# A change to a kernel

A Trainium2 kernel in raw Bass for eight cores. Each change is traced through the code before it is run; then its result is given, and at the end why.

## The inputs

From the reference program:

~~~python
kernel_name = 'mk_macaron_d1_jaxref_4096_70c49c'
~~~

The reference program's inputs, by name, type and shape, before any split over the cores:

~~~text
L0_attn_x: float32 [2, 4096, 4096]
L0_attn_Wq: float32 [4096, 4096]
L0_attn_Wk: float32 [128, 4096]
L0_attn_Wv: float32 [128, 4096]
L0_attn_Wo: float32 [4096, 4096]
L0_ffn_W_base: float32 [4096, 4096]
L0_ffn_b_base: float32 [4096]
L0_ffn_W_router: float32 [8, 4096]
L0_ffn_A: float32 [8, 16, 4096]
L0_ffn_B: float32 [8, 4096, 16]
~~~

## The kernel

This version passes the check below. Parts that the changes do not touch are left out, as marked.

~~~python
import numpy as np
import concourse.bass as bass
import concourse.mybir as mybir
from concourse.bass_utils import run_bass_kernel_spmd
from contextlib import ExitStack
F32 = mybir.dt.float32
BF16 = mybir.dt.bfloat16
AX = mybir.AxisListType
ALU = mybir.AluOpType
ACT = mybir.ActivationFunctionType
D = 4096
NC = 32
H = 32
DH = 128
OWN = 1024
EXT = 1536
NKC = EXT // 128
SCALE = 1.0 / float(np.sqrt(128.0))
EPS = 1e-5
AW = 56784
def resh(ap, shape):
    names = [chr(97 + i) for i in range(len(shape))]
    return ap.rearrange("p (" + " ".join(names) + ") -> p " + " ".join(names),
                        **{n: s for n, s in zip(names, shape)})
class Region:
    def __init__(self, t, off, words):
        self.t, self.off, self.end = t, off, off + words
    def f32(self, words, shape=None):
        o = self.off
        self.off += words
        assert self.off <= self.end, (self.off, self.end)
        ap = self.t[:, o:o + words]
        return resh(ap, shape) if shape else ap
    def bf16(self, n, shape=None):
        ap = self.f32((n + 1) // 2).bitcast(BF16)
        return resh(ap, shape) if shape else ap
    def sub(self, words):
        o = self.off
        self.off += words
        assert self.off <= self.end, (self.off, self.end)
        return Region(self.t, o, words)
    def again(self):
        return Region(self.t, self.off, self.end - self.off)
def program(T):
    nc = bass.Bass("TRN2", target_bir_lowering=False, dynamic_dma_scratch_size=2048)
    dt = lambda n, s, d=F32, k="ExternalInput": nc.dram_tensor(n, s, d, kind=k).ap()
# ... lines 47 to 66 left out
    E = ctx.enter_context
    arena = E(nc.sbuf_tensor("arena", [128, AW], F32))
    PS = E(nc.psum_tensor("PS", [128, 4096], F32))
    bank = lambda b: PS[:, b * 512:(b + 1) * 512]
    bankh = lambda b: PS[:, b * 512:(b + 1) * 512].bitcast(BF16)
    tk = lambda t: slice(t * 512, (t + 1) * 512)
    root = Region(arena, 0, AW)
    cst = root.sub(1488)
    XCR = [root.sub(8192) for _ in range(3)]
    OR = root.sub(16384)
    WR = [root.sub(2048) for _ in range(3)]
    SGR = root.sub(4096)
    KVR = root.sub(4096)
    xc = [r.again().bf16(NC * 512, (NC, 512)) for r in XCR]
# ... lines 81 to 112 left out
    ring4 = [ring_r.again().f32(4096)[:, k * 1024:(k + 1) * 1024] for k in range(4)]
# ... lines 114 to 118 left out
    f1 = dict(ar=f_ar, acc1=accr.f32(1536), acc2=accr.f32(1536))
# ... lines 120 to 133 left out
    OT = OR.again().bf16(2 * H * 512, (2, H, 512))
    x1r = XCR[1].again()
    f2 = dict(ar=x1r.bf16(NC * 136, (NC, 136)), bb=x1r.bf16(D),
              xs=[x1r.f32(512) for _ in range(4)], tmp=[x1r.f32(512) for _ in range(2)],
              hw=x1r.bf16(OWN))
    kv2 = KVR.again()
    f2.update(acc1=kv2.f32(1024), acc2=kv2.f32(1024), sqs=[kv2.f32(512) for _ in range(2)],
              rh=kv2.f32(1024))
    FF = {"f1": f1, "wo": f2, "f2": f2}
# ... lines 143 to 160 left out
    x2s = [up0[:, 4096 + k * 1024:4096 + (k + 1) * 1024] for k in range(4)]
    x2s += [x2v[:, k * 1024:(k + 1) * 1024] for k in range(8)]
    upo = OR.again().f32(8192)
    x2s += [upo[:, k * 1024:(k + 1) * 1024] for k in range(8)]
    xc3 = [xc[0], xc[2]]
    NAMES = ["eye", "cst", "setup", "cast", "rcopy", "pcopy", "hwcopy", "acczero",
             "moments", "sqrt", "normed", "turned", "mturn", "dmul", "hwt", "evac", "acc",
             "mlow", "mrcol", "mhwt", "mk", "mout", "mstat",
             "sq", "meanback", "varback", "ln", "rs1", "tables", "kvhalf", "krope", "vmul", "vdone",
             "mkv", "mvt", "c1v", "c1p", "mq", "rope", "qshift", "qmul", "qadd", "msc", "sig", "mav", "comb", "mtr", "ocopy",
             "c2v", "c2p"]
    NAMES += ["stg%d" % k for k in range(2)] + ["xa%d" % k for k in range(6)] + ["xb%d" % k for k in range(6)]
    NAMES += ["xs%d" % k for k in range(4)] + ["st%d" % k for k in range(4)]
    NAMES += ["rg%d" % k for k in range(8)] + ["ry%d" % k for k in range(20)] + ["cs%d" % k for k in range(2)]
    S = {n: E(nc.semaphore("s_" + n)) for n in NAMES}
    C = {n: 0 for n in NAMES}
    def up(name, key, by=1):
        C[name] += by
        T[name, key] = C[name]
        return S[name], by
    def at(name, key):
        return S[name], T.get((name, key), 1)
    TK, TV, TQ, TO, TF = 32, 33, 34, 66, 98
# ... lines 184 to 188 left out
    HALF = {key: m for m, key in enumerate(halves) if key is not None}
# ... lines 190 to 207 left out
    def half_dst(key):
        k, hf = key
        ch = slice(hf * 16, (hf + 1) * 16)
        if k == "wa":
            return f1["ar"][:, ch, 0:128]
        if k == "wa2":
            return f2["ar"][:, ch, 0:128]
        if k == "bs":
            return resh(f1["bb"], (NC, 128))[:, ch, :]
        if k == "bs2":
            return resh(f2["bb"], (NC, 128))[:, ch, :]
        return wring[k % 3][:, ch, :]
# ... lines 220 to 227 left out
    EV = [("f1",) + p for p in order1] + [("wo",) + p for p in ordero] + [("f2",) + p for p in order2]
    EN = {key: n for n, key in enumerate(EV)}
    MM = [("f1",) + p for p in order1] + [("wo",) + p for p in ordero] + [("f2",) + p for p in prods2]
    MN = {key: n for n, key in enumerate(MM)}
    def bank_of(key):
        base = {"f1": 0, "wo": 96, "f2": 96}[key[0]]
        return (MN[key] - base) % 4
    def before_in_bank(key):
        n = MN[key] - 4
        return MM[n] if n >= 0 and (key[0] != "wo" or n >= 96) else None
    tile_last = {}
    for of in range(32):
        tile_last[of] = ("mk", ("f1", of, 2 if of < 29 else 1))
        tile_last[TO + of] = ("mout", ("wo", of, 1))
        tile_last[TF + of] = ("mk", ("f2", of, 1))
    tile_last[TK] = ("mkv", (1, 0))
    tile_last[TV] = ("mkv", (1, 1))
    for h in range(H):
        tile_last[TQ + h] = ("mq", 2 * h + 1)
    xslot = [4, 5, 1, 2, 0, 1, 2, 0, 1, 2, 0, 3]
    def xhalf(i, n):
        return last_x[n] if i == 11 else xbuf[xslot[i]][:, n * 2048:(n + 1) * 2048]
    x1_seq = [(t, c) for t in (2, 0, 1) for c in range(0, NC, 2)]
    x1_slot = [n % 8 if n < 32 else n % 4 for n in range(48)]
# ... lines 252 to 254 left out
        while nx < 48 and nx - (8 if nx < 36 else 4) <= n:
            x1_after[n].append(nx)
            nx += 1
    x1_of = {}
    for n, (t, c) in enumerate(x1_seq):
        x1_of[(t, c)] = x1_of[(t, c + 1)] = n
    c1 = lambda n: "c1p" if n % 4 == 3 else "c1v"
    MB = {2: (6, 4), 0: (7, 5), 1: (6, 4)}
    x2_seq = [(t, c) for t in range(2) for c in range(0, NC, 2)]
    x2_slot = [n if n < 12 else 12 + (n - 12) % 8 for n in range(32)]
    x2_after, nx = [], 20
    for n in range(32):
        x2_after.append([])
        while nx < 32 and nx - 8 <= n:
            x2_after[n].append(nx)
            nx += 1
    x2_of = {}
    for n, (t, c) in enumerate(x2_seq):
        x2_of[(t, c)] = x2_of[(t, c + 1)] = n
    c2 = lambda n: "c2p" if n % 4 == 3 else "c2v"
    MB2 = {0: (6, 4), 1: (7, 5)}
    NU = 2 * H
    SC_AT = [19, 21, 23, 25, 27, 29]
    SB = [(2,), (3,), (4,), (5,), (0, 1), (6, 7)]
    AV_AT = {14: 0, 16: 1}
    kv_bank = {2: (0, 1), 0: (2, 3), 1: (4, 5)}
    def ext_slot(e):
        return 8 + e if e < 2 else (e - 2 if e < 10 else e)
    def s_col(j, p):
        if 2 <= j <= 5:
            return (j - 2) * 512 + p * 128
        if j < 2:
            return 2048 + j * 256 + p * 128
        return 2560 + (j - 6) * 256 + (p - 2) * 128
    def sc_bank(u, k):
        return 2 + (6 * u + k) % 3
    def sync(sy):
        def half(*key):
            m = HALF[key]
            if m == 11:
                sy.wait_ge(*at("normed", 11))
            elif m >= 2:
                sy.wait_ge(*at("cast", m - 2))
            sy.dma_start(out=stg[m % 2], in_=half_src(key)).then_inc(*up("stg%d" % (m % 2), m, 16))
        def tile(k):
            half(k, 0)
            half(k, 1)
        def landed(*key):
            m = HALF[key]
            sy.wait_ge(*at("stg%d" % (m % 2), m))
        def piece(i):
            k = xslot[i]
            earlier = [j for j in range(i) if xslot[j] == k]
            if earlier:
                sy.wait_ge(*at("normed", earlier[-1]))
            if i == 11:
                sy.wait_ge(*at("cast", HALF[("wa", 1)]))
            sy.dma_start(out=xhalf(i, 0), in_=xp_h[i][:, 0:2048]).then_inc(*up("xa%d" % k, i, 16))
            sy.dma_start(out=xhalf(i, 1), in_=xp_h[i][:, 2048:4096]).then_inc(*up("xb%d" % k, i, 16))
        def come(i):
            sy.wait_ge(*at("xb%d" % xslot[i], i))
        def residual(n):
# ... lines 317 to 320 left out
            if stage == "wo" and n - 96 < 4:
                sy.wait_ge(*at("mq", NU - 1))
            elif n >= 4:
                sy.wait_ge(*at("st%d" % k, n - 4))
# ... lines 325 to 333 left out
            sy.dma_start(out=FF[stage]["xs"][k], in_=src[t, of]).then_inc(*up("xs%d" % k, n, 16))
        def x1_load(n):
            t, c = x1_seq[n]
            k = x1_slot[n]
            earlier = [j for j in range(n) if x1_slot[j] == k]
            if earlier:
                sy.wait_ge(*at(c1(earlier[-1]), earlier[-1]))
            for of in (c, c + 1):
                m = EN["f1", of, t]
                sy.wait_ge(*at("st%d" % (m % 4), m))
            if n < 8:
                sy.wait_ge(*at("hwcopy", ("f1", 2)))
                sy.wait_ge(*at("mturn", (10, 3)))
                sy.wait_ge(*at("normed", 11))
            sy.dma_start(out=resh(ring4[k], (2, 512)), in_=x1h[t, c:c + 2].rearrange("c p n -> p c n")
                         ).then_inc(*up("rg%d" % k, n, 16))
        def x1_loads_behind(first, count):
            for n in range(first, first + count):
                for m in x1_after[n]:
                    x1_load(m)
# ... lines 354 to 405 left out
        def residual1(n):
            if n < 96:
                residual(n)
# ... lines 409 to 423 left out
        x1_loads_behind(26, 3)
        def table(t, j, earlier):
            sy.wait_ge(*at("mk", ("f1", 31, 1)))
            if earlier is not None:
                sy.wait_ge(*at("tables", (earlier, 1)))
            sy.dma_start(out=csr[2 * j], in_=cos_h[t]).then_inc(*up("cs%d" % j, (t, 0), 16))
            sy.dma_start(out=csr[2 * j + 1], in_=sin_h[t]).then_inc(*up("cs%d" % j, (t, 1), 16))
# ... lines 431 to 443 left out
        for n in range(96, 101):
            residual(n)
        def x2_load(n):
            t, c = x2_seq[n]
            k = x2_slot[n]
            if n >= 20:
                sy.wait_ge(*at(c2(n - 8), n - 8))
            for of in (c, c + 1):
                m = EN["wo", of, t]
                sy.wait_ge(*at("st%d" % (m % 4), m))
            if n < 12:
                sy.wait_ge(*at("mtr", NU - 1))
                sy.wait_ge(*at("ocopy", NU - 1))
                sy.wait_ge(*at("comb", (NU - 1, 3)))
                sy.wait_ge(*at("qadd", NU - 1))
                sy.wait_ge(*at("mq", NU - 1))
            else:
                sy.wait_ge(*at("mout", ("wo", 31, 0)))
            sy.dma_start(out=resh(x2s[k], (2, 512)), in_=x2h[t, c:c + 2].rearrange("c p n -> p c n")
                         ).then_inc(*up("ry%d" % k, n, 16))
        def x2_loads_behind(first, count):
            for n in range(first, first + count):
                for m in x2_after[n]:
                    x2_load(m)
        def residualo(n):
            if n < 160:
                residual(n)
# ... lines 471 to 529 left out
    def gpsimd(q):
# ... lines 531 to 535 left out
        def store(stage, of, t, sums=True):
            n = EN[stage, of, t]
            f = FF[stage]
            xs = f["xs"][n % 4]
            dst = {"f1": x1h, "wo": x2h, "f2": out_h}[stage]
            q.wait_ge(*at("evac", n))
            q.dma_start(out=dst[t, of], in_=xs).then_inc(*up("st%d" % (n % 4), n, 16))
            if sums:
                a1 = f["acc1"][:, tk(t)]
                a2 = f["acc2"][:, tk(t)]
                if (stage, t) in last_sum:
                    q.wait_ge(*at("acc", ("a2", last_sum[stage, t])))
                q.tensor_tensor(a1, a1, xs, ALU.add).then_inc(*up("acc", ("a1", n)))
                q.wait_ge(*at("sq", n))
                q.tensor_tensor(a2, a2, f["sqs"][n % 2], ALU.add).then_inc(*up("acc", ("a2", n)))
                last_sum[stage, t] = n
        for of, t in order1[:87]:
            store("f1", of, t)
        def center1(first, count):
            for n in range(first, first + count):
                if n % 4 == 3:
                    t, c = x1_seq[n]
                    q.wait_ge(*at("rg%d" % x1_slot[n], n))
                    q.wait_ge(*at("meanback", ("f1", t)))
                    q.wait_ge(*at("mk", ("f1", 31, t)))
                    q.tensor_tensor(xc[t][:, c:c + 2, :], resh(ring4[x1_slot[n]], (2, 512)),
                                    f1["acc1"][:, tk(t)].unsqueeze(1).broadcast_to([128, 2, 512]),
                                    ALU.subtract).then_inc(*up("c1p", n))
        store("f1", 29, 2, False)
        store("f1", 30, 2, False)
        store("f1", 31, 2, False)
        center1(0, 2)
        store("f1", 29, 0, False)
        center1(2, 5)
        store("f1", 30, 0, False)
        center1(7, 5)
        store("f1", 31, 0, False)
        center1(12, 4)
        store("f1", 29, 1, False)
        center1(16, 5)
        store("f1", 30, 1, False)
        center1(21, 5)
        store("f1", 31, 1, False)
        center1(26, 22)
        for u in range(NU):
            q.wait_ge(*at("qshift", u))
            if u == 0:
                q.wait_ge(*at("tables", (1, 1)))
            q.tensor_tensor(rt2[u % 2], rt2[u % 2], tab[u % 2][1], ALU.mult).then_inc(*up("qmul", u))
            q.wait_ge(*at("qmul", u))
            q.wait_ge(*at("rope", u))
            if u >= 2:
                q.wait_ge(*at("sig", (u - 2, 5)))
            q.tensor_tensor(qrb[u % 2], rt1[u % 2], rt2[u % 2], ALU.add).then_inc(*up("qadd", u))
        q.wait_ge(*at("acczero", "wo"))
        q.drain()
        store("wo", 0, 0)
        store("wo", 0, 1)
        for of in range(1, 29):
            for t in range(2):
                store("wo", of, t)
        def center2(first, count):
            for n in range(first, first + count):
                if n % 4 == 3:
                    t, c = x2_seq[n]
                    q.wait_ge(*at("ry%d" % x2_slot[n], n))
                    q.wait_ge(*at("meanback", ("wo", t)))
                    if n >= 8:
                        q.wait_ge(*at("c2v", 2))
                        q.wait_ge(*at("c2p", 3))
                    if n >= 16:
                        q.wait_ge(*at("c2v", 10))
                        q.wait_ge(*at("c2p", 11))
                    q.tensor_tensor(xc3[t][:, c:c + 2, :], resh(x2s[x2_slot[n]], (2, 512)),
                                    f2["acc1"][:, tk(t)].unsqueeze(1).broadcast_to([128, 2, 512]),
                                    ALU.subtract).then_inc(*up("c2p", n))
        store("wo", 29, 0, False)
        store("wo", 30, 0, False)
        store("wo", 31, 0, False)
        center2(0, 3)
        store("wo", 29, 1, False)
        center2(3, 5)
        store("wo", 30, 1, False)
        center2(8, 5)
        store("wo", 31, 1, False)
        center2(13, 19)
        for of, t in order2:
            store("f2", of, t, False)
        for n in range(220, 224):
            q.wait_ge(*at("st%d" % (n % 4), n))
    def scalar(a):
        def cast(*key, parts=1, behind=None):
# ... lines 628 to 639 left out
        def tile(k, parts=1):
            cast(k, 0, parts=parts)
            cast(k, 1, parts=parts)
        def deviation(i):
            a.wait_ge(*at("moments", i))
            a.activation(std[i % 2], meanvar[i % 2][:, 1:2], ACT.Sqrt, bias=eps4, scale=4.0).then_inc(*up("sqrt", i))
        def turned(i):
            t, p = i // 4, i % 4
            for g in range(4):
                a.wait_ge(*at("mturn", (i, g)))
                a.activation(xc[t][:, 8 * g:8 * g + 8, p * 128:(p + 1) * 128],
                             resh(bankh(6 + g % 2)[:, 0:1024], (8, 128)), ACT.Copy).then_inc(*up("turned", (i, g)))
        def gate(stage, t):
            if stage == "f2":
                a.wait_ge(*at("mrcol", t))
                if t > 0:
                    a.wait_ge(*at("hwt", (stage, t - 1)))
                a.activation(rcol, bank(6)[:, 0:4], ACT.Copy).then_inc(*up("rcopy", t))
            a.wait_ge(*at("dmul", (stage, t)))
            a.activation(p1, dm, ACT.Sigmoid, scale=2.0)
            a.activation(p2, dm, ACT.Sigmoid, scale=-2.0).then_inc(*up("pcopy", (stage, t)))
        def hwcopy(stage, t):
            a.wait_ge(*at("mhwt", (stage, t)))
            a.activation(FF[stage]["hw"][:, tk(t)], bankh(4)[:, 0:512], ACT.Copy).then_inc(*up("hwcopy", (stage, t)))
        def sq(stage, of, t):
            n = EN[stage, of, t]
            f = FF[stage]
            a.wait_ge(*at("evac", n))
            if stage == "wo" and n - 96 < 2:
                a.wait_ge(*at("acczero", "wo"))
            elif n >= 2:
                a.wait_ge(*at("acc", ("a2", n - 2)))
            a.activation(f["sqs"][n % 2], f["xs"][n % 4], ACT.Square).then_inc(*up("sq", n))
        def late(stage, of, t):
            n = EN[stage, of, t]
            f = FF[stage]
            s = f["sqs"][n % 2].bitcast(BF16)
            a.wait_ge(*at("evac", n))
            ps, po, pt = EV[n - 2]
            if po < 29:
                a.wait_ge(*at("acc", ("a2", n - 2)))
            else:
                a.wait_ge(*at("mstat", (ps, pt, po - 29)))
            a.activation(s[:, 0:512], f["xs"][n % 4], ACT.Copy)
            a.activation(s[:, 512:1024], f["xs"][n % 4], ACT.Square).then_inc(*up("sq", n))
        def stat(stage, t, mb):
            f = FF[stage]
            a.wait_ge(*at("mstat", (stage, t, 2)))
            a.activation(f["acc1"][:, tk(t)], bank(mb), ACT.Copy)
            a.activation(f["acc2"][:, tk(t)], bank(mb), ACT.Square).then_inc(*up("meanback", (stage, t)))
        a.dma_start(out=eyef, in_=eye_h).then_inc(*up("eye", 0, 16))
        a.dma_start(out=bh, in_=bb_h).then_inc(*up("cst", 1, 16))
# ... lines 692 to 766 left out
        def rs1(t):
            a2 = f1["acc2"][:, tk(t)]
            a.wait_ge(*at("varback", ("f1", t)))
            a.activation(a2, a2, ACT.Ln, bias=eps1, scale=1.0).then_inc(*up("ln", ("f1", t)))
            a.wait_ge(*at("ln", ("f1", t)))
            a.activation(a2, a2, ACT.Exp, scale=-0.5).then_inc(*up("rs1", t))
# ... lines 773 to 777 left out
        def ocopy(u):
            a.wait_ge(*at("mtr", u))
            if u == 0:
                a.wait_ge(*at("vdone", 1))
                for of, t in ((31, 0), (31, 2), (31, 1), (30, 1), (29, 1)):
                    n = EN["f1", of, t]
                    a.wait_ge(*at("st%d" % (n % 4), n))
                a.wait_ge(*at("c1p", 47))
            a.activation(OT[:, u % 2, u // 2, :], bankh(7)[:, 0:512], ACT.Copy).then_inc(*up("ocopy", u))
        def sigmoid(u, k):
            a.wait_ge(*at("msc", (u, k)))
            if u >= 2:
                a.wait_ge(*at("mav", (u - 2, 3)))
            a.activation(sgb[u % 2][:, k * 512:(k + 1) * 512], bank(sc_bank(u, k)), ACT.Sigmoid,
                         scale=SCALE).then_inc(*up("sig", (u, k)))
        def qshift(u):
            a.wait_ge(*at("rope", u))
            if u >= 2:
                a.wait_ge(*at("qadd", u - 2))
            a.activation(rt2[u % 2][0:64], bank(u % 2)[64:128], ACT.Copy)
            a.activation(rt2[u % 2][64:128], bank(u % 2)[0:64], ACT.Copy).then_inc(*up("qshift", u))
        for u in range(NU):
            qshift(u)
# ... lines 801 to 812 left out
        for of in range(1, 29):
            if of > 1:
                tile(TO + of + 2)
            if of == 4:
                a.wait_ge(*at("mq", NU - 1))
                a.activation(f2["ar"][:, :, 128:136], resh(rst, (NC, 8)), ACT.Copy)
            for t in range(2):
# ... lines 820 to 838 left out
        def rs2(t):
            rh = f2["rh"][:, tk(t)]
            a.wait_ge(*at("varback", ("wo", t)))
            a.activation(rh, f2["acc2"][:, tk(t)], ACT.Ln, bias=eps4, scale=4.0).then_inc(*up("ln", ("wo", t)))
            a.wait_ge(*at("ln", ("wo", t)))
            a.activation(rh, rh, ACT.Exp, scale=-0.5).then_inc(*up("rs1", ("wo", t)))
# ... lines 845 to 858 left out
    def vector(v):
# ... lines 860 to 864 left out
        def moments(i):
            j, k = i % 2, xslot[i]
            for g in range(8):
                if g == 0:
                    v.wait_ge(*at("xa%d" % k, i))
                if g == 4:
                    v.wait_ge(*at("xb%d" % k, i))
                v.bn_stats(stats[j][:, g, :], xhalf(i, g // 4)[:, (g % 4) * 512:(g % 4 + 1) * 512])
            v.drain()
            v.bn_aggr(meanvar[j], stats[j]).then_inc(*up("moments", i))
# ... lines 875 to 910 left out
        def gated(stage, t):
# ... lines 912 to 918 left out
            if (stage, t) != ("f1", 0):
                v.wait_ge(*at("mhwt", (stage, t - 1) if t > 0 else ("f1", 2)))
            for p in range(3):
                v.tensor_tensor(h4[:, p], resh(arv[:, p, 0:128], (8, 16)),
# ... lines 923 to 926 left out
        def evac(stage, of, t):
            key = (stage, of, t)
            n = EN[key]
            f = FF[stage]
            xs = f["xs"][n % 4]
            b = bank(bank_of(key))
            v.wait_ge(*at("mout", key))
            v.wait_ge(*at("xs%d" % (n % 4), n))
            if stage == "wo":
                v.tensor_tensor(xs, b, xs, ALU.add).then_inc(*up("evac", n))
            elif stage == "f1":
                v.scalar_tensor_tensor(xs, b, bh[:, of:of + 1], xs, ALU.add, ALU.add).then_inc(*up("evac", n))
            else:
                if of == 0:
                    v.wait_ge(*at("rs1", ("wo", t)))
                v.tensor_tensor(b, b, f["rh"][:, tk(t)], ALU.mult)
                v.drain()
                v.scalar_tensor_tensor(xs, b, bh[:, of:of + 1], xs, ALU.add, ALU.add).then_inc(*up("evac", n))
        def varback(stage, t, sb):
            a2 = FF[stage]["acc2"][:, tk(t)]
            v.wait_ge(*at("meanback", (stage, t)))
            v.tensor_tensor(a2, bank(sb), a2, ALU.subtract).then_inc(*up("varback", (stage, t)))
        moments(0)
        v.wait_ge(*at("eye", 0))
# ... lines 951 to 977 left out
            evac("f1", of, t)
        for of in range(3, 29):
            for t in range(3):
                evac("f1", of, t)
        def center1(first, count):
            for n in range(first, first + count):
                if n % 4 != 3:
                    t, c = x1_seq[n]
                    v.wait_ge(*at("rg%d" % x1_slot[n], n))
                    if n % 16 == 0:
                        v.wait_ge(*at("meanback", ("f1", t)))
                        v.wait_ge(*at("mk", ("f1", 31, t)))
                    v.tensor_tensor(xc[t][:, c:c + 2, :], resh(ring4[x1_slot[n]], (2, 512)),
                                    bank(MB[t][0]).unsqueeze(1).broadcast_to([128, 2, 512]),
                                    ALU.subtract).then_inc(*up("c1v", n))
        evac("f1", 29, 2)
        evac("f1", 30, 2)
        evac("f1", 31, 2)
        varback("f1", 2, 4)
        center1(0, 2)
        evac("f1", 29, 0)
# ... lines 999 to 1009 left out
        def tables(t, j):
            a2 = f1["acc2"][:, tk(t)]
            v.wait_ge(*at("cs%d" % j, (t, 1)))
            v.wait_ge(*at("rs1", t))
            v.tensor_tensor(tab[t][0], csr[2 * j], a2, ALU.mult)
            v.tensor_tensor(tab[t][1], csr[2 * j + 1], a2, ALU.mult).then_inc(*up("tables", (t, 1)))
            v.drain()
        def rotate(src, tb, r1, r2):
            v.tensor_tensor(r1, src, tb[0], ALU.mult)
            v.tensor_tensor(r2[0:64], src[64:128], tb[1][0:64], ALU.mult)
            return v.tensor_tensor(r2[64:128], src[0:64], tb[1][64:128], ALU.mult)
        def keys(t):
            v.wait_ge(*at("mkv", (t, 0)))
            if t == 2:
                v.wait_ge(*at("c1v", 30))
                v.wait_ge(*at("c1p", 31))
            rotate(bank(kv_bank[t][0]), tab[t], f1["tmp"][0], f1["tmp"][1]).then_inc(*up("kvhalf", (t, 0)))
            v.drain()
            v.tensor_tensor(krb[:, tk(t)], f1["tmp"][0], f1["tmp"][1], ALU.add).then_inc(*up("krope", t))
        def values(t):
            j = t % 2
            v.wait_ge(*at("mkv", (t, 1)))
            if t == 2:
                v.wait_ge(*at("mstat", ("f1", 1, 2)))
            if t == 0:
                v.wait_ge(*at("mvt", 2))
            v.tensor_tensor(vTb[j], bank(kv_bank[t][1]), f1["acc2"][:, tk(t)],
                            ALU.mult).then_inc(*up("vmul", t))
        def values_back(t):
            sl = slice(t * 4, t * 4 + 4)
            v.wait_ge(*at("mvt", t))
            v.tensor_tensor(vext[:, sl, 0:128], resh(bankh(7)[:, 0:512], (4, 128)),
                            vmb[:, sl].unsqueeze(2).broadcast_to([128, 4, 128]), ALU.mult)
            v.tensor_copy(vext[:, sl, 128:129], vmb[:, sl].unsqueeze(2)).then_inc(*up("vdone", t))
        center1(26, 3)
        varback("f1", 1, 4)
# ... lines 1046 to 1062 left out
        values_back(1)
        def rope(u):
            j = u % 2
            v.wait_ge(*at("mq", u))
            if u >= 2:
                v.wait_ge(*at("qadd", u - 2))
            v.tensor_tensor(rt1[j], bank(j), tab[j][0], ALU.mult).then_inc(*up("rope", u))
        def combine(u, p):
            sm = usm[p // 2]
            s0 = bank(5)[:, 128:129]
            win = bass.AP(s0.tensor, s0.offset, [s0.ap[0], (512, 2), (130, 2), (130, 2)])
            Q = (u % 2) * 4 + p
            v.wait_ge(*at("mav", (u, p + 1)))
            v.reduce_sum(resh(sm[:, 0:4], (2, 2)), win, axis=AX.X)
            v.drain()
# ... lines 1078 to 1090 left out
            if u >= 2 and p == 0:
                v.wait_ge(*at("mtr", u - 2))
            for i in range(2):
                v.scalar_tensor_tensor(obf[(u % 2) * 4 + p + i], bank(5 + i)[:, 260:388],
                                       sm[:, 9 + 2 * i:10 + 2 * i], utm[2 * i + 1],
                                       ALU.mult, ALU.add).then_inc(*up("comb", (u, p + i)))
        for u in range(NU + 2):
            if u < NU:
# ... lines 1099 to 1101 left out
            if 1 <= u <= NU:
                combine(u - 1, 0)
        v.wait_ge(*at("mav", (NU - 1, 3)))
        v.memset(f2["acc1"], 0.0)
        v.memset(f2["acc2"], 0.0).then_inc(*up("acczero", "wo"))
        for of, t in ordero[:58]:
            evac("wo", of, t)
        def center2(first, count):
            for n in range(first, first + count):
                if n % 4 != 3:
                    t, c = x2_seq[n]
                    v.wait_ge(*at("ry%d" % x2_slot[n], n))
                    if n % 16 == 0:
                        v.wait_ge(*at("meanback", ("wo", t)))
                    if n == 8:
                        v.wait_ge(*at("c2p", 3))
                    if n == 16:
                        v.wait_ge(*at("c2p", 11))
                    v.tensor_tensor(xc3[t][:, c:c + 2, :], resh(x2s[x2_slot[n]], (2, 512)),
                                    bank(MB2[t][0]).unsqueeze(1).broadcast_to([128, 2, 512]),
                                    ALU.subtract).then_inc(*up("c2v", n))
        evac("wo", 29, 0)
        evac("wo", 30, 0)
        evac("wo", 31, 0)
        varback("wo", 0, 4)
        center2(0, 3)
        evac("wo", 29, 1)
# ... lines 1129 to 1145 left out
    def tensor(t_):
        pe = t_
        def weights(k, c):
            if c == 0:
                pe.wait_ge(*at("cast", HALF[(k, 0)]))
            if c == 16:
                pe.wait_ge(*at("cast", HALF[(k, 1)]))
# ... lines 1153 to 1191 left out
        def rcolumn(t):
            rh = f2["rh"][:, tk(t)]
            pe.wait_ge(*at("rs1", ("wo", t)))
            if t == 1:
                pe.wait_ge(*at("rcopy", 0))
            for p in range(3):
                pe.matmul(bank(6)[:, p:p + 1], rh[0:1, p * 128:(p + 1) * 128], one1[0:1, 0:1], start=True, stop=True)
            pe.matmul(bank(6)[:, 3:4], rh[0:1, 384:512], one1[0:1, 0:1], start=True,
                      stop=True).then_inc(*up("mrcol", t))
        def gtrans(stage, t):
            pe.wait_ge(*at("hwt", (stage, t)))
            for p in range(3):
                pe.transpose(bankh(4)[:, p * 128:(p + 1) * 128], hwt[:, p * 128:(p + 1) * 128], idb)
            pe.transpose(bankh(4)[:, 384:512], hwt[:, 384:512], idb).then_inc(*up("mhwt", (stage, t)))
        def products(key, xct, k, between=None, stop=False, last=True):
            w = wring[k % 3]
            b = bank(bank_of(key))
            prior = before_in_bank(key)
            if prior is not None:
                pe.wait_ge(*at("evac", EN[prior]))
            for c in range(NC):
                weights(k, c)
                mm = pe.matmul(b, w[:, c, :], xct[:, c, :], start=(c == 0), stop=(stop and c == NC - 1))
                if c == NC - 1:
                    mm.then_inc(*up("mout" if stop else "mk", key))
                if between is not None:
                    between(c)
        def bias(key):
            stage, of, t = key
            f = FF[stage]
            if of < 3:
                pe.wait_ge(*at("hwcopy", (stage, t)))
            pe.matmul(bank(bank_of(key)), f["bb"][:, of * 128:(of + 1) * 128], f["hw"][:, tk(t)], start=False,
                      stop=True).then_inc(*up("mout", key))
        def stat(stage, t, n, mb, sb):
            f = FF[stage]
            if n == 0:
                last = EN[stage, 28, t]
                pe.wait_ge(*at("acc", ("a2", last)))
                pe.matmul(bank(mb), onesf, f["acc1"][:, tk(t)], start=True, stop=False)
                pe.matmul(bank(sb), onesf, f["acc2"][:, tk(t)], start=True, stop=False)
            m = EN[stage, 29 + n, t]
            s = f["sqs"][m % 2].bitcast(BF16)
            pe.wait_ge(*at("sq", m))
            pe.matmul(bank(mb), onesb, s[:, 0:512], start=False, stop=(n == 2))
            pe.matmul(bank(sb), onesb, s[:, 512:1024], start=False,
                      stop=(n == 2)).then_inc(*up("mstat", (stage, t, n)))
        def lowranks(t, behind=None):
            for p in range(4):
                lowrank("f1", xc[t], t, p)
                if behind is not None:
                    turn(behind[p], 2 * (p % 2))
                    turn(behind[p], 2 * (p % 2) + 1)
        def turns(i, places):
            def between(c):
                if c in places:
                    turn(i, places.index(c))
            return between
        def group0(of, t, between=None):
            products(("f1", of, t), xc[t], of, between)
# ... lines 1252 to 1266 left out
        def biases(c):
            if c == 7:
                pe.wait_ge(*at("cast", HALF[("bs", 0)]))
                bias(("f1", 0, 0))
                bias(("f1", 1, 0))
# ... lines 1272 to 1290 left out
        def stat1(t, n):
            def between(c):
                if c == 18:
                    if n == 0 and t == 2:
                        pe.wait_ge(*at("turned", (11, 3)))
                        pe.wait_ge(*at("hwcopy", ("f1", 2)))
                        pe.wait_ge(*at("hwt", ("f1", 2)))
                    stat("f1", t, n, *MB[t])
            return between
        def stat11(c):
            if c == 18:
                pe.wait_ge(*at("c1v", 14))
                pe.wait_ge(*at("varback", ("f1", 2)))
                stat("f1", 1, 0, *MB[1])
        def group1(of, t, between=None):
            products(("f1", of, t), xc[t], of, between)
            bias(("f1", of, t))
        group1(29, 2)
# ... lines 1309 to 1316 left out
        def keyval(t, which, between=None):
# ... lines 1318 to 1327 left out
                pe.wait_ge(*at("evac", EN["f1", 31, 1]))
            if (t, which) == (1, 0):
                pe.wait_ge(*at("varback", ("f1", 1)))
            for c in range(NC):
                if c % 2 == 0:
                    n = x1_of[(t, c)]
                    pe.wait_ge(*at(c1(n), n))
                weights(k, c)
                mm = pe.matmul(bank(b), w[:, c, :], xc[t][:, c, :], start=(c == 0), stop=(c == NC - 1))
                if c == NC - 1:
                    mm.then_inc(*up("mkv", (t, which)))
                if between is not None:
                    between(c)
        def vtrans(t):
            pe.wait_ge(*at("vmul", t))
            if t == 2:
                pe.wait_ge(*at("c1v", 30))
                pe.wait_ge(*at("c1p", 31))
            if t == 0:
                pe.wait_ge(*at("vdone", 2))
            if t == 1:
                pe.wait_ge(*at("vdone", 0))
            for p in range(3):
                pe.transpose(bankh(7)[:, p * 128:(p + 1) * 128], vTb[t % 2][:, p * 128:(p + 1) * 128], idb)
            pe.transpose(bankh(7)[:, 384:512], vTb[t % 2][:, 384:512], idb).then_inc(*up("mvt", t))
        def stat12(c):
            if c == 10:
                stat("f1", 1, 1, *MB[1])
            if c == 18:
                stat("f1", 1, 2, *MB[1])
# ... lines 1358 to 1362 left out
        def queries(u, between=None):
            h, hf = u // 2, u % 2
            w = wring[(TQ + h) % 3]
            if u >= 2:
                pe.wait_ge(*at("rope", u - 2))
                pe.wait_ge(*at("qshift", u - 2))
            else:
                pe.wait_ge(*at(*(("kvhalf", (2, 0)) if u == 0 else ("vmul", 2))))
            for c in range(NC):
                if h == 0 and c % 2 == 0:
                    n = x1_of[(hf, c)]
                    pe.wait_ge(*at(c1(n), n))
                weights(TQ + h, c)
                mm = pe.matmul(bank(u % 2), w[:, c, :], xc[hf][:, c, :], start=(c == 0), stop=(c == NC - 1))
                if c == NC - 1:
                    mm.then_inc(*up("mq", u))
                if between is not None:
                    between(c)
        def score(u, k):
# ... lines 1382 to 1384 left out
            if k == 0:
                pe.wait_ge(*at("qadd", u))
            if u == 0 and k < 3:
                pe.wait_ge(*at("vdone", 1))
            else:
                pe.wait_ge(*at("sig", (u, k - 3) if k >= 3 else (u - 1, k + 3)))
            for i, j in enumerate(js):
                s = ext_slot(4 * (u % 2) + j)
# ... lines 1393 to 1395 left out
                if i == len(js) - 1:
                    mm.then_inc(*up("msc", (u, k)))
        def weigh(u, p):
            b = bank(5 + p % 2)
            if p == 0:
                pe.wait_ge(*at("sig", (u, 5)))
            if p >= 2:
                pe.wait_ge(*at("comb", (u, p - 2)))
            elif u > 0:
                pe.wait_ge(*at("comb", (u - 1, p + 2)))
            for i in range(6):
                j = 2 * (p // 2) + i
                o = s_col(j, p)
                mm = pe.matmul(b[:, (i // 2) * 130:(i // 2) * 130 + 130], sgb[u % 2][:, o:o + 128],
                               vext[:, ext_slot(4 * (u % 2) + j), :], start=(i % 2 == 0), stop=(i % 2 == 1))
            mm.then_inc(*up("mav", (u, p)))
        def otrans(u):
            pe.wait_ge(*at("comb", (u, 3)))
            if u > 0:
                pe.wait_ge(*at("ocopy", u - 1))
            for p in range(3):
                pe.transpose(bankh(7)[:, p * 128:(p + 1) * 128], obf[(u % 2) * 4 + p], idb)
            pe.transpose(bankh(7)[:, 384:512], obf[(u % 2) * 4 + 3], idb).then_inc(*up("mtr", u))
        def attend(u):
            def between(c):
                if u >= 1 and c in AV_AT:
                    weigh(u - 1, AV_AT[c])
                if u >= 2 and c == 17:
                    otrans(u - 2)
                if u < NU and c in SC_AT:
                    score(u, SC_AT.index(c))
                if u >= 1 and c == 31:
                    weigh(u - 1, 2)
                    weigh(u - 1, 3)
            return between
# ... lines 1431 to 1435 left out
        for u in range(NU - 1):
            queries(u + 1, attend(u))
        def first(t, u, between):
            pe.wait_ge(*at("ocopy", u - 3))
            pe.wait_ge(*at("rope", u - 2 if t == 1 else u - 1))
            pe.wait_ge(*at("qshift", u - 2 if t == 1 else u - 1))
            w = wring[TO % 3]
            for c in range(NC):
                if c < 31:
                    weights(TO, c)
                    pe.matmul(bank(t), w[:, c, :], OT[:, t, c, :], start=(c == 0), stop=False)
                between(c)
        def last_head(t):
            pe.wait_ge(*at("ocopy", NU - 2 + t))
            pe.matmul(bank(t), wring[TO % 3][:, 31, :], OT[:, t, 31, :], start=False,
                      stop=True).then_inc(*up("mout", ("wo", 0, t)))
# ... lines 1452 to 1455 left out
        def stat2(t, n):
            def between(c):
                if c == 18:
                    if n == 0 and t == 0:
                        pe.wait_ge(*at("sig", (NU - 1, 5)))
                        pe.wait_ge(*at("comb", (NU - 1, 3)))
                    stat("wo", t, n, *MB2[t])
            return between
        for of in range(1, 29):
            for t in range(2):
                if of == 1:
                    pe.wait_ge(*at("sig", (NU - 1, 3 + t)))
                products(("wo", of, t), OT[:, t], TO + of, stop=True)
                if of == 1 and t == 0:
# ... lines 1470 to 1476 left out
        def centred(t, between=None):
            def run(c):
                if between is not None:
                    between(c)
                if c % 2 == 1 and c < 31:
                    n = x2_of[(t, c + 1)]
                    pe.wait_ge(*at(c2(n), n))
            pe.wait_ge(*at(c2(16 * t), 16 * t))
            return run
        def group2(of, t, between=None):
            products(("f2", of, t), xc3[t], TF + of, between)
        group2(0, 0, centred(0, stat2(1, 2)))
        for p in range(4):
            lowrank("f2", xc3[0], 0, p)
# ... lines 1491 to 1519 left out
def build():
    T = {}
    program(T)[1].close()
    known = dict(T)
    made = program(T)
    assert known == T
    return made
def _rope_tables(pos):
    inv = 1.0 / (10000.0 ** (np.arange(0, DH, 2, dtype=np.float32) / np.float32(DH)))
    f = np.outer(pos.astype(np.float32), inv)
    cos = np.zeros((len(pos), DH), dtype=np.float32)
    sin = np.zeros((len(pos), DH), dtype=np.float32)
    cos[:, 0::2] = np.cos(f); cos[:, 1::2] = np.cos(f)
    sin[:, 0::2] = np.sin(f); sin[:, 1::2] = np.sin(f)
    return cos, sin
def _tiles(w):
    o, i = w.shape
    return np.ascontiguousarray(
        w.reshape(o // 128, 128, i // 128, 128).transpose(0, 3, 2, 1)).reshape(o // 128, 128, i)
def kernel(L0_attn_x, L0_attn_Wq, L0_attn_Wk, L0_attn_Wv, L0_attn_Wo,
           L0_ffn_W_base, L0_ffn_b_base, L0_ffn_W_router, L0_ffn_A, L0_ffn_B):
    x = np.asarray(L0_attn_x, np.float32)
    B, S, _ = x.shape
# ... lines 1543 to 1547 left out
        wo=_tiles(f(L0_attn_Wo)),
# ... lines 1549 to 1602 left out
~~~

## The check

Each version is built for the chip and then run in the instruction-level simulator with its race detector on. The run must end, and the outputs must be finite and agree with the reference within bounds. A version can fail by a data race, a semaphore race, a deadlock, NaN or inf, wrong values, a read of memory that it has not written, or a refusal by the build. The simulator fills memory that was never written with NaN and refuses most reads of bytes that still belong to an earlier tile.

## Change 1, to the kernel above

~~~diff
--- before.py
+++ after.py
@@ -167,8 +167,8 @@
              "moments", "sqrt", "normed", "turned", "mturn", "dmul", "hwt", "evac", "acc",
              "mlow", "mrcol", "mhwt", "mk", "mout", "mstat",
              "sq", "meanback", "varback", "ln", "rs1", "tables", "kvhalf", "krope", "vmul", "vdone",
-             "mkv", "mvt", "c1v", "c1p", "mq", "rope", "qshift", "qmul", "qadd", "msc", "sig", "mav", "comb", "mtr", "ocopy",
-             "c2v", "c2p"]
+             "mkv", "mvt", "c1v", "mq", "rope", "qshift", "qmul", "qadd", "msc", "sig", "mav", "comb", "mtr", "ocopy",
+             "c2v"]
     NAMES += ["stg%d" % k for k in range(2)] + ["xa%d" % k for k in range(6)] + ["xb%d" % k for k in range(6)]
     NAMES += ["xs%d" % k for k in range(4)] + ["st%d" % k for k in range(4)]
     NAMES += ["rg%d" % k for k in range(8)] + ["ry%d" % k for k in range(20)] + ["cs%d" % k for k in range(2)]
@@ -258,7 +258,6 @@
     x1_of = {}
     for n, (t, c) in enumerate(x1_seq):
         x1_of[(t, c)] = x1_of[(t, c + 1)] = n
-    c1 = lambda n: "c1p" if n % 4 == 3 else "c1v"
     MB = {2: (6, 4), 0: (7, 5), 1: (6, 4)}
     x2_seq = [(t, c) for t in range(2) for c in range(0, NC, 2)]
     x2_slot = [n if n < 12 else 12 + (n - 12) % 8 for n in range(32)]
@@ -271,7 +270,6 @@
     x2_of = {}
     for n, (t, c) in enumerate(x2_seq):
         x2_of[(t, c)] = x2_of[(t, c + 1)] = n
-    c2 = lambda n: "c2p" if n % 4 == 3 else "c2v"
     MB2 = {0: (6, 4), 1: (7, 5)}
     NU = 2 * H
     SC_AT = [19, 21, 23, 25, 27, 29]
@@ -337,7 +335,7 @@
             k = x1_slot[n]
             earlier = [j for j in range(n) if x1_slot[j] == k]
             if earlier:
-                sy.wait_ge(*at(c1(earlier[-1]), earlier[-1]))
+                sy.wait_ge(*at("c1v", earlier[-1]))
             for of in (c, c + 1):
                 m = EN["f1", of, t]
                 sy.wait_ge(*at("st%d" % (m % 4), m))
@@ -447,7 +445,7 @@
             t, c = x2_seq[n]
             k = x2_slot[n]
             if n >= 20:
-                sy.wait_ge(*at(c2(n - 8), n - 8))
+                sy.wait_ge(*at("c2v", n - 8))
             for of in (c, c + 1):
                 m = EN["wo", of, t]
                 sy.wait_ge(*at("st%d" % (m % 4), m))
@@ -551,32 +549,15 @@
                 last_sum[stage, t] = n
         for of, t in order1[:87]:
             store("f1", of, t)
-        def center1(first, count):
-            for n in range(first, first + count):
-                if n % 4 == 3:
-                    t, c = x1_seq[n]
-                    q.wait_ge(*at("rg%d" % x1_slot[n], n))
-                    q.wait_ge(*at("meanback", ("f1", t)))
-                    q.wait_ge(*at("mk", ("f1", 31, t)))
-                    q.tensor_tensor(xc[t][:, c:c + 2, :], resh(ring4[x1_slot[n]], (2, 512)),
-                                    f1["acc1"][:, tk(t)].unsqueeze(1).broadcast_to([128, 2, 512]),
-                                    ALU.subtract).then_inc(*up("c1p", n))
         store("f1", 29, 2, False)
         store("f1", 30, 2, False)
         store("f1", 31, 2, False)
-        center1(0, 2)
         store("f1", 29, 0, False)
-        center1(2, 5)
         store("f1", 30, 0, False)
-        center1(7, 5)
         store("f1", 31, 0, False)
-        center1(12, 4)
         store("f1", 29, 1, False)
-        center1(16, 5)
         store("f1", 30, 1, False)
-        center1(21, 5)
         store("f1", 31, 1, False)
-        center1(26, 22)
         for u in range(NU):
             q.wait_ge(*at("qshift", u))
             if u == 0:
@@ -594,31 +575,12 @@
         for of in range(1, 29):
             for t in range(2):
                 store("wo", of, t)
-        def center2(first, count):
-            for n in range(first, first + count):
-                if n % 4 == 3:
-                    t, c = x2_seq[n]
-                    q.wait_ge(*at("ry%d" % x2_slot[n], n))
-                    q.wait_ge(*at("meanback", ("wo", t)))
-                    if n >= 8:
-                        q.wait_ge(*at("c2v", 2))
-                        q.wait_ge(*at("c2p", 3))
-                    if n >= 16:
-                        q.wait_ge(*at("c2v", 10))
-                        q.wait_ge(*at("c2p", 11))
-                    q.tensor_tensor(xc3[t][:, c:c + 2, :], resh(x2s[x2_slot[n]], (2, 512)),
-                                    f2["acc1"][:, tk(t)].unsqueeze(1).broadcast_to([128, 2, 512]),
-                                    ALU.subtract).then_inc(*up("c2p", n))
         store("wo", 29, 0, False)
         store("wo", 30, 0, False)
         store("wo", 31, 0, False)
-        center2(0, 3)
         store("wo", 29, 1, False)
-        center2(3, 5)
         store("wo", 30, 1, False)
-        center2(8, 5)
         store("wo", 31, 1, False)
-        center2(13, 19)
         for of, t in order2:
             store("f2", of, t, False)
         for n in range(220, 224):
@@ -782,7 +744,7 @@
                 for of, t in ((31, 0), (31, 2), (31, 1), (30, 1), (29, 1)):
                     n = EN["f1", of, t]
                     a.wait_ge(*at("st%d" % (n % 4), n))
-                a.wait_ge(*at("c1p", 47))
+                a.wait_ge(*at("c1v", 47))
             a.activation(OT[:, u % 2, u // 2, :], bankh(7)[:, 0:512], ACT.Copy).then_inc(*up("ocopy", u))
         def sigmoid(u, k):
             a.wait_ge(*at("msc", (u, k)))
@@ -981,15 +943,14 @@
                 evac("f1", of, t)
         def center1(first, count):
             for n in range(first, first + count):
-                if n % 4 != 3:
-                    t, c = x1_seq[n]
-                    v.wait_ge(*at("rg%d" % x1_slot[n], n))
-                    if n % 16 == 0:
-                        v.wait_ge(*at("meanback", ("f1", t)))
-                        v.wait_ge(*at("mk", ("f1", 31, t)))
-                    v.tensor_tensor(xc[t][:, c:c + 2, :], resh(ring4[x1_slot[n]], (2, 512)),
-                                    bank(MB[t][0]).unsqueeze(1).broadcast_to([128, 2, 512]),
-                                    ALU.subtract).then_inc(*up("c1v", n))
+                t, c = x1_seq[n]
+                v.wait_ge(*at("rg%d" % x1_slot[n], n))
+                if n % 16 == 0:
+                    v.wait_ge(*at("meanback", ("f1", t)))
+                    v.wait_ge(*at("mk", ("f1", 31, t)))
+                v.tensor_tensor(xc[t][:, c:c + 2, :], resh(ring4[x1_slot[n]], (2, 512)),
+                                bank(MB[t][0]).unsqueeze(1).broadcast_to([128, 2, 512]),
+                                ALU.subtract).then_inc(*up("c1v", n))
         evac("f1", 29, 2)
         evac("f1", 30, 2)
         evac("f1", 31, 2)
@@ -1022,7 +983,7 @@
             v.wait_ge(*at("mkv", (t, 0)))
             if t == 2:
                 v.wait_ge(*at("c1v", 30))
-                v.wait_ge(*at("c1p", 31))
+                v.wait_ge(*at("c1v", 31))
             rotate(bank(kv_bank[t][0]), tab[t], f1["tmp"][0], f1["tmp"][1]).then_inc(*up("kvhalf", (t, 0)))
             v.drain()
             v.tensor_tensor(krb[:, tk(t)], f1["tmp"][0], f1["tmp"][1], ALU.add).then_inc(*up("krope", t))
@@ -1108,18 +1069,17 @@
             evac("wo", of, t)
         def center2(first, count):
             for n in range(first, first + count):
-                if n % 4 != 3:
-                    t, c = x2_seq[n]
-                    v.wait_ge(*at("ry%d" % x2_slot[n], n))
-                    if n % 16 == 0:
-                        v.wait_ge(*at("meanback", ("wo", t)))
-                    if n == 8:
-                        v.wait_ge(*at("c2p", 3))
-                    if n == 16:
-                        v.wait_ge(*at("c2p", 11))
-                    v.tensor_tensor(xc3[t][:, c:c + 2, :], resh(x2s[x2_slot[n]], (2, 512)),
-                                    bank(MB2[t][0]).unsqueeze(1).broadcast_to([128, 2, 512]),
-                                    ALU.subtract).then_inc(*up("c2v", n))
+                t, c = x2_seq[n]
+                v.wait_ge(*at("ry%d" % x2_slot[n], n))
+                if n % 16 == 0:
+                    v.wait_ge(*at("meanback", ("wo", t)))
+                if n == 8:
+                    v.wait_ge(*at("c2v", 3))
+                if n == 16:
+                    v.wait_ge(*at("c2v", 11))
+                v.tensor_tensor(xc3[t][:, c:c + 2, :], resh(x2s[x2_slot[n]], (2, 512)),
+                                bank(MB2[t][0]).unsqueeze(1).broadcast_to([128, 2, 512]),
+                                ALU.subtract).then_inc(*up("c2v", n))
         evac("wo", 29, 0)
         evac("wo", 30, 0)
         evac("wo", 31, 0)
@@ -1331,7 +1291,7 @@
             for c in range(NC):
                 if c % 2 == 0:
                     n = x1_of[(t, c)]
-                    pe.wait_ge(*at(c1(n), n))
+                    pe.wait_ge(*at("c1v", n))
                 weights(k, c)
                 mm = pe.matmul(bank(b), w[:, c, :], xc[t][:, c, :], start=(c == 0), stop=(c == NC - 1))
                 if c == NC - 1:
@@ -1342,7 +1302,7 @@
             pe.wait_ge(*at("vmul", t))
             if t == 2:
                 pe.wait_ge(*at("c1v", 30))
-                pe.wait_ge(*at("c1p", 31))
+                pe.wait_ge(*at("c1v", 31))
             if t == 0:
                 pe.wait_ge(*at("vdone", 2))
             if t == 1:
@@ -1371,7 +1331,7 @@
             for c in range(NC):
                 if h == 0 and c % 2 == 0:
                     n = x1_of[(hf, c)]
-                    pe.wait_ge(*at(c1(n), n))
+                    pe.wait_ge(*at("c1v", n))
                 weights(TQ + h, c)
                 mm = pe.matmul(bank(u % 2), w[:, c, :], xc[hf][:, c, :], start=(c == 0), stop=(c == NC - 1))
                 if c == NC - 1:
@@ -1480,8 +1440,8 @@
                     between(c)
                 if c % 2 == 1 and c < 31:
                     n = x2_of[(t, c + 1)]
-                    pe.wait_ge(*at(c2(n), n))
-            pe.wait_ge(*at(c2(16 * t), 16 * t))
+                    pe.wait_ge(*at("c2v", n))
+            pe.wait_ge(*at("c2v", 16 * t))
             return run
         def group2(of, t, between=None):
             products(("f2", of, t), xc3[t], TF + of, between)
~~~

### Trace

1. The hunks, in order.
 - `NAMES` loses `c1p` and `c2p`; the lambdas `c1` and `c2` go.
 - `x1_load` and `x2_load` (sync) wait on `c1v` / `c2v` for ring slot reuse.
 - `gpsimd` loses both `center1` and `center2`, which wrote every fourth pair of `xc` / `xc3`.
 - `ocopy` waits `c1v` 47.
 - `vector` `center1` and `center2` now take every n. They read `ring4` / `x2s` and the PSUM bank `MB[t][0]` / `MB2[t][0]`.
 - `keys`, `vtrans`, `keyval`, `queries` and `centred` wait on the `v` names.

2. Names and counts. `up("c1v", n)` now runs for n = 0..47 on one engine, so `c1v` at n is n+1. Before, n=14 was the 12th increment; now it is 15. n=47 gives 48. `c2v` at 31 gives 32. `at` falls back to 1 for an unknown key, so a leftover `c1p` would raise a KeyError at `S[name]`; no printed line keeps one. `c1v` and `c2v` are each incremented by compute instructions of a single engine, Vector, so different increments cannot meet one wait. That question closes.

3. Ring slots. `x1_load(8)` reuses slot 0 and waits `c1v` 0 (value 1). `x1_load(11)` reuses slot 3 and waits `c1v` 3 (value 4), the very op that read slot 3. `x1_load(47)` uses slot 3, whose last earlier user is 43, value 44. The readers are matched. Loads are asked for in n order and the Vector takes them in n order, so a load waits only for an earlier n. The printed lines show no circle.

4. Operands of the new trips. At n=3, Vector reads `ring4[3]` in SBUF and `bank(6)` in PSUM, which is one PSUM tensor input, legal for VectorE. The removed Pool form read `f1["acc1"]` in SBUF instead. That is the substantive alteration: trips with n % 4 == 3 now read a PSUM bank that they did not touch before. Every later writer of banks 6 and 7 therefore needs a fresh look.

5. Waits lost with the Pool block: `meanback` and `mk ("f1", 31, t)`. Vector waits for both at n = 0, 16 and 32, and n=3, 15 and 47 follow in its queue. Those close.

6. Bank 7, read for t=0 by n = 16..31. The next printed writer is `vtrans(2)`, which transposes into `bankh(7)` after `c1v` 30 and now `c1v` 31, value 32. The n=31 read ends first. Closed.

7. Bank 6 for t=1, n = 32..47. The next printed writer is `weigh(0, 1)` on `bank(6)`, in `attend(1)`, run inside `queries(2)`. `queries(1)` precedes it and waits `c1v` for `x1_of[(1, 30)]` = 47. Closed for the last trip.

8. Bank 6 for t=2, n = 0..15. `MB[2]` and `MB[1]` are both (6, 4), so the statistics of t=1 reuse the bank. The writer is `stat11`:
 `pe.wait_ge(*at("c1v", 14))`, `pe.wait_ge(*at("varback", ("f1", 2)))`, then `stat("f1", 1, 0, *MB[1])`.
 The diff leaves this wait at 14. Its value is 15, while the read at n=15 raises `c1v` to 16. In the earlier version n=15 ran on Pool from SBUF, so 14 really was the last reader of bank 6. Does anything else hold the write until n=15 is done?

9. Inside `stat` with n == 0: `pe.wait_ge(*at("acc", ("a2", last)))` with last = (28, 1), a Pool add made before any centring. Then at once `pe.matmul(bank(mb), onesf, f["acc1"][:, tk(t)], start=True, stop=False)` writes bank 6. The wait `sq` of (29, 1), which leads back through `evac` on Vector, stands after that matmul and cannot protect it. `varback ("f1", 2)` precedes `center1(0, 2)` on Vector, so it says nothing about n=15.

10. Could the surrounding tensor work order it? The calls that place `stat11` are left out (1309-1316 or 1358-1362).
 - If it sits in a late group such as (31, 1), `products` waits only for the evacuation four products earlier in its bank, and the weights of tile 31 were cast for its first use. If the printed Pool sequence is a guide to Vector's, that evacuation lies before n=7. An earlier `stat` for t=0 would carry `sq` of (31, 0), whose evacuation comes after n=11 at most.
 - If it sits in the first `keyval` of t=2, at c == 18 the `c1v` waits of that function reach only n=9.
 - A place after a whole pass over t=2 would close it, and there the wait for 14 would have been redundant. The wait at 14 indicates that it is the ordering edge.

11. Following the schedule: Vector finishes n=14, `c1v` becomes 15, PE may issue the ones matmul into bank 6, while Vector starts n=15, reading all 512 columns of bank 6 on 128 partitions. Nothing printed orders the pair. The Trainium skill states that a TensorE write and a VectorE read of one bank and quadrant at once raise a collision and spoil the read. A late `rg7` load for n=15 would make it worse: the mean of t=2 would be overwritten before it is read.

12. The second half. `center2` for t=0 reads bank 6 for n = 0..15 and t=1 reads bank 7. `centred(0)` waits, at c=29, for `x2_of[(0, 30)]` = 15, inside `group2(0, 0, ...)`. So tensor writes to bank 6 after that product follow all readers. Overlay waits: n=8 waits `c2v` 3 (4) and n=16 waits `c2v` 11 (12), each satisfied by earlier ops of the same queue. These close.

13. `keys(2)` on Vector now waits `c1v` 31 on its own engine. If the left-out calls placed n=31 after `keys(2)`, it would stop for ever; earlier only 30 had to precede it. Lines 1046-1062 are not shown, so this stays open.

14. Weighing. The met fault is the unordered pair at bank 6: Vector's n=15 subtraction against the first matmul of `stat("f1", 1, 0)`, since the wait at 14 now stops one reader short. It comes before `keys(2)`, and an unordered pair is reported whatever the timing. Wrong values would only be its consequence. The remaining doubt is the unseen place of `stat11`. The forecast is a data race on PSUM.

Verdict before the run: it fails with a data race (chance of passing: 10 in 100).

### Result

The version failed with a data race.

~~~text
PsumBankConflict: PSUM bank conflict (core 0): PE WRITE(PS) and the earlier DVE READ(PS) both use PSUM bank 6, partitions 0-31, and nothing orders them: the earlier instruction is DVE instruction #293 and engine PE is only synchronized with DVE instructions through #292.
Prior Instruction I-6805 : DVE TensorTensor out=[dt.bfloat16@arena_set+51104:[[113568, 128], [1, 1024]]] in=[dt.float32@arena_set+55760:[[56784, 128], [1, 1024]], dt.float32@PS_set+3072:[[4096, 128], [0, 2], [1, 512]]] op=AluOpType.subtract  update:S[s_c1v]++1
Current Instruction I-14224 :  PE Matmult out=[dt.float32@PS_set+3072:[[4096, 128], [1, 512]]] in=[dt.float32@arena_set+31312:[[56784, 128], [1, 512]], dt.float32@arena_set+128:[[56784, 128], [1, 128]]] start_tensor_calc=True stop_tensor_calc=False tile_size=(128, 128) tile_position=(0, 0) 
~~~

## Trying a fix

Step 8 found this fault. The Vector subtraction writes at 51104, which is `xc[2]` at c=30, so n=15; PE's write at 3072 is bank 6. PE is synchronized through #292, the value 15 of `c1v` 14. `stat11` needs n=15, value 16.

~~~diff
--- before.py
+++ after.py
@@ -1260,5 +1260,5 @@
         def stat11(c):
             if c == 18:
-                pe.wait_ge(*at("c1v", 14))
+                pe.wait_ge(*at("c1v", 15))
                 pe.wait_ge(*at("varback", ("f1", 2)))
                 stat("f1", 1, 0, *MB[1])
~~~

The wait for 16 puts every t=2 read of bank 6 before the ones matmul. The printed waits for 30 already have 31 beside them, and `centred` reaches 15. New risk: a circle, if Vector takes n=15 behind an evacuation that follows `stat11`. The old Pool order had n=15 before the store of (29, 1), so that is unlikely. The self-wait of `keys(2)` on 31 and left-out waits on `c1v` or `c2v` remain doubts. Chance of passing: 77 in 100.

The patched version passed the check.

The pass confirms that value 16 orders the last t=2 reader of bank 6 before the ones matmul, and that the feared circle does not arise; the patched version was not run on a chip. It cures the fault and keeps all 48 and 32 centring trips on Vector. The printed lines show no other place to mend.

## Why change 1 failed

The deciding rule is the bank order in the message: a TensorE write must be ordered, directly or through a chain of waits, after each earlier Vector read of the same bank and quadrant. Before the change n=14 was the last Vector read of bank 6 for t=2, and its count of 12 sufficed. The Trainium skill's PSUM page says such a collision mostly spoils the read, so a run on a chip can return wrong data; a late read would also get the overwritten mean.

The trace in hindsight. The forecast before the run was right, and steps 8 and 9 decided it: step 8 found the uncovered reader, and step 9 ruled out `acc`, the late `sq` and `varback` as edges.

Steps 10 and 13 rested on left-out lines. The message settles step 10: the place of `stat11` gives no order past #292. Step 13 asked whether `keys(2)` might wait for n=31 before it runs. The patched version keeps that wait and ends, so n=31 comes first there. The second-half reads of step 12 also stand in the patched version.

To carry over. When trips of a loop move to an engine that reads a PSUM bank the old engine did not, find the last reader of each bank again and check that every later access to it by another engine, such as a matmul, is ordered after that trip, by its count or by another chain of waits. Include the waits that the diff leaves alone.
